# A change to a kernel

A Trainium2 kernel in Tile for eight cores. Each change is traced through the code before it is run; then its result is given, and at the end why.

## The reference

~~~python
import numpy as np
import jax
import jax.numpy as jnp
def _softmax(x, axis=-1):
    return jax.nn.softmax(x, axis=axis)
def _gelu(x):
    return jax.nn.gelu(x, approximate=True)
def _silu(x):
    return jax.nn.silu(x)
def _sigmoid(x):
    return jax.nn.sigmoid(x)
def _layernorm(x, axis=-1, eps=1e-05):
    m = jnp.mean(x, axis=axis, keepdims=True)
    v = jnp.var(x, axis=axis, keepdims=True)
    return (x - m) / jnp.sqrt(v + eps)
def _scatter_add(tgt, idx, src, axis=0):
    return tgt.at[idx].add(src)
def _segment_sum(src, seg, n):
    return jax.ops.segment_sum(src, seg, n)
kernel_name = 'mk_cond_resid_d1_seqx_r2_7e819d'
def setup_float32(seed: int=0):
    np.random.seed(seed)
    _w = jnp.asarray
    def _rec_inputs():
        import jax
        import jax.numpy as jnp
        _rk = jax.random.key(0)
        x = -0.000125 + 0.9999 * jax.random.normal(jax.random.fold_in(_rk, 1), (8, 512, 512), jnp.float32)
        _lenS = 512 - jax.random.randint(jax.random.fold_in(_rk, 7), (8,), 0, max(1, 512 // 4) + 1, jnp.int32)
        _lenS2 = 512 - jax.random.randint(jax.random.fold_in(_rk, 8), (8,), 0, max(1, 512 // 4) + 1, jnp.int32)
        cond_1024 = -0.00493535 + 1.00056 * jax.random.normal(jax.random.fold_in(_rk, 11), (8, 512), jnp.float32)
        return (x, cond_1024)
    x, cond_1024 = _rec_inputs()
    def _L0_cond_setup():
        import jax, jax.numpy as jnp
        import numpy as np
        import math
        N, T, D, H = (64, 256, 512, 512)
        def lstm_forward(x, h0, Wx, Wh, b):
            Hd = h0.shape[1]
            xW = jnp.einsum('ntd,dg->ntg', x, Wx) + b
            c0 = jnp.zeros_like(h0)
            def step(carry, xw_t):
                prev_h, prev_c = carry
                a = xw_t + prev_h @ Wh
                i = jax.nn.sigmoid(a[:, :Hd])
                f = jax.nn.sigmoid(a[:, Hd:2 * Hd])
                o = jax.nn.sigmoid(a[:, 2 * Hd:3 * Hd])
                g = jnp.tanh(a[:, 3 * Hd:])
                next_c = f * prev_c + i * g
                next_h = o * jnp.tanh(next_c)
                return ((next_h, next_c), next_h)
            (_, _), hs = jax.lax.scan(step, (h0, c0), jnp.swapaxes(xW, 0, 1))
            return jnp.swapaxes(hs, 0, 1)
        key = jax.random.key(0)
        k1, k2, k3, k4 = jax.random.split(key, 4)
        x = jax.random.normal(k1, (N, T, D), dtype=jnp.float32)
        h0 = jax.random.normal(k2, (N, H), dtype=jnp.float32)
        Wx = jax.random.normal(k3, (D, 4 * H), dtype=jnp.float32) / math.sqrt(D)
        Wh = jax.random.normal(k4, (H, 4 * H), dtype=jnp.float32) / math.sqrt(H)
        b = jnp.zeros((4 * H,), dtype=jnp.float32)
        return {'x': x, 'h0': h0, 'Wx': Wx, 'Wh': Wh, 'b': b}
    _L0_cond_all = _L0_cond_setup()
    _L0_cond_in = {k: v for k, v in _L0_cond_all.items() if k in ('Wx', 'Wh', 'b')}
    del _L0_cond_all
    return {'x': x, 'cond_1024': cond_1024, 'L0_cond_Wx': _L0_cond_in['Wx'], 'L0_cond_Wh': _L0_cond_in['Wh'], 'L0_cond_b': _L0_cond_in['b']}
def reference_float32(x, cond_1024, L0_cond_Wx, L0_cond_Wh, L0_cond_b):
    import jax
    import jax.numpy as jnp
    def _L0_cond_ref(x, h0, Wx, Wh, b):
        import jax, jax.numpy as jnp
        import numpy as np
        import math
        N, T, D, H = (64, 256, 512, 512)
        def lstm_forward(x, h0, Wx, Wh, b):
            Hd = h0.shape[1]
            xW = jnp.einsum('ntd,dg->ntg', x, Wx) + b
            c0 = jnp.zeros_like(h0)
            def step(carry, xw_t):
                prev_h, prev_c = carry
                a = xw_t + prev_h @ Wh
                i = jax.nn.sigmoid(a[:, :Hd])
                f = jax.nn.sigmoid(a[:, Hd:2 * Hd])
                o = jax.nn.sigmoid(a[:, 2 * Hd:3 * Hd])
                g = jnp.tanh(a[:, 3 * Hd:])
                next_c = f * prev_c + i * g
                next_h = o * jnp.tanh(next_c)
                return ((next_h, next_c), next_h)
            (_, _), hs = jax.lax.scan(step, (h0, c0), jnp.swapaxes(xW, 0, 1))
            return jnp.swapaxes(hs, 0, 1)
        return lstm_forward(x, h0, Wx, Wh, b)
    x = x + _L0_cond_ref(x, cond_1024, L0_cond_Wx, L0_cond_Wh, L0_cond_b)
    return x
_drawn_inputs = setup_float32
def setup_float32(seed=0):
    import zlib
    import numpy as np
    out = dict(_drawn_inputs(seed))
    spreads = {'L0_cond_b': (0.0, 0.1)}
    factors = {}
    for name, (base, spread) in spreads.items():
        noise = np.random.default_rng([zlib.crc32(name.encode()), seed]).standard_normal(out[name].shape)
        drawn = base * np.exp(spread * noise) if base else spread * noise
        out[name] = jnp.asarray(drawn.astype(out[name].dtype))
    for name, factor in factors.items():
        out[name] = (out[name] * factor).astype(out[name].dtype)
    return out
def setup_inputs():
    return {k: jnp.asarray(v).astype(jnp.bfloat16) for k, v in setup_float32(0).items()}
def reference(**inputs):
    out = reference_float32(**{k: v.astype(jnp.float32) for k, v in inputs.items()})
    return jax.tree.map(lambda v: v.astype(jnp.bfloat16), out)
~~~

## The kernel

This version passes the check below.

~~~python
import concourse.bass as bass
import concourse.tile as tile
from concourse import mybir, replica_groups as rg
BF = mybir.dt.bfloat16
F32 = mybir.dt.float32
I32 = mybir.dt.int32
AF = mybir.ActivationFunctionType
OP = mybir.AluOpType
AX = mybir.AxisListType
ET = mybir.EngineType
N, T, D, H = 8, 512, 512, 512
W = 14
L = 10
S = 50
K = W + L
PB = 4
SH = 7
NJ = 52
Q = (0, 1, 3, 2)
PH = (8, 9, 0, 1, 2, 3, 6, 7, 4, 5)
GROUPS = tuple((k,) for k in range(W, K))
THR = 2.0 ** -6
assert K - 1 + L * (S - 1) >= T
def input_shard_spec():
    return {"x": (("core_a", "core_b", "hbm"), None, None)}
def sequential(tc, ins, x, out):
    nc = tc.nc
    cond, Wx, Wh, b = (ins[k] for k in ("cond_1024", "L0_cond_Wx", "L0_cond_Wh", "L0_cond_b"))
    with (
        tc.sbuf_pool(name="sq", bufs=1) as const,
        tc.sbuf_pool(name="sqw", bufs=2) as work,
        tc.psum_pool(name="sqp", bufs=1) as psp,
    ):
        wx = const.tile([128, 4, 2048], BF, name="swx")
        wh = const.tile([128, 4, 2048], BF, name="swh")
        nc.sync.dma_start(out=wx[:], in_=Wx[:, :].rearrange("(k p) c -> p k c", p=128))
        nc.scalar.dma_start(out=wh[:], in_=Wh[:, :].rearrange("(k p) c -> p k c", p=128))
        brow = const.tile([16, 128], BF, name="sbrow")
        nc.sync.dma_start(out=brow[:], in_=b[:].rearrange("(t p) -> t p", p=128))
        crow = const.tile([N, 512], BF, name="scrow")
        nc.scalar.dma_start(out=crow[:], in_=cond[:, :])
        ident = const.tile([128, 128], BF, name="sid")
        nc.gpsimd.memset(ident[:], 0.0)
        nc.gpsimd.affine_select(out=ident[:], in_=ident[:], compare_op=OP.not_equal, fill=1.0,
                                base=0, pattern=[[-1, 128]], channel_multiplier=1)
        pb = psp.tile([128, 16], F32, name="spb")
        nc.tensor.matmul(pb[:], brow[:], ident[0:16, 0:16], start=True, stop=True)
        bT = const.tile([128, 16], F32, name="sbT")
        nc.vector.tensor_copy(bT[:], pb[:])
        def transposed(dst, src):
            pt = psp.tile([128, 4, N], F32, name="spt")
            for k in range(4):
                nc.tensor.matmul(pt[:, k, :], src[:, k * 128 : k * 128 + 128], ident[0:N, 0:N], start=True, stop=True)
            nc.vector.tensor_copy(dst[:], pt[:])
        h = const.tile([128, 4, N], BF, name="sh")
        c = const.tile([128, 4, N], F32, name="sc")
        transposed(h, crow)
        nc.vector.memset(c[:], 0.0)
        with tc.For_i(0, T, 1) as t:
            xr = work.tile([N, D], BF, name="sxr")
            nc.sync.dma_start(out=xr[:], in_=x[:, bass.ds(t, 1), :].rearrange("n t d -> (n t) d"))
            xT = work.tile([128, 4, N], BF, name="sxT")
            transposed(xT, xr)
            ps = psp.tile([128, 16, N], F32, name="sps")
            for u in range(16):
                for k in range(4):
                    nc.tensor.matmul(ps[:, u, :], wx[:, k, u * 128 : u * 128 + 128], xT[:, k, :],
                                     start=(k == 0), stop=False)
                for k in range(4):
                    nc.tensor.matmul(ps[:, u, :], wh[:, k, u * 128 : u * 128 + 128], h[:, k, :],
                                     start=False, stop=(k == 3))
            ga = work.tile([128, 16, N], F32, name="sga")
            nc.vector.tensor_tensor(ga[:], ps[:], bT[:].unsqueeze(2).to_broadcast([128, 16, N]), OP.add)
            gs = work.tile([128, 16, N], F32, name="sgs")
            nc.scalar.activation(gs[:, 0:12], ga[:, 0:12], AF.Sigmoid)
            nc.scalar.activation(gs[:, 12:16], ga[:, 12:16], AF.Tanh)
            nc.vector.tensor_tensor(c[:], gs[:, 4:8], c[:], OP.mult)
            ig = work.tile([128, 4, N], F32, name="sig")
            nc.vector.tensor_tensor(ig[:], gs[:, 0:4], gs[:, 12:16], OP.mult)
            nc.vector.tensor_tensor(c[:], c[:], ig[:], OP.add)
            th = work.tile([128, 4, N], F32, name="sth")
            nc.scalar.activation(th[:], c[:], AF.Tanh)
            nc.vector.tensor_tensor(h[:], gs[:, 8:12], th[:], OP.mult)
            py = psp.tile([N, 4, 128], F32, name="spy")
            for k in range(4):
                nc.tensor.matmul(py[:, k, :], h[:, k, :], ident[:], start=True, stop=True)
            yo = work.tile([N, D], BF, name="syo")
            nc.vector.tensor_tensor(yo[:], py[:].rearrange("p k d -> p (k d)"), xr[:], OP.add)
            nc.scalar.dma_start(out=out[:, bass.ds(t, 1), :].rearrange("n t d -> (n t) d"), in_=yo[:])
def kernel(tc, ins, outs):
    nc = tc.nc
    out = outs[0]
    with (
        tc.sbuf_pool(name="const", bufs=1) as const,
        tc.sbuf_pool(name="work", bufs=3) as work,
        tc.psum_pool(name="pg", bufs=1) as pg,
        tc.psum_pool(name="pp", bufs=4) as pp,
    ):
        with tc.manual_schedule():
            cnt, xall = segments(tc, ins, out, const, work, pg, pp)
        flag = nc.values_load(cnt[:], min_val=0, max_val=1024, skip_runtime_bounds_check_because="a count of 1024 entries")
    with tc.If(flag > 0):
        sequential(tc, ins, xall, out)
def segments(tc, ins, out, const, work, pg, pp):
    nc = tc.nc
    x, cond, Wx, Wh, b = (ins[k] for k in ("x", "cond_1024", "L0_cond_Wx", "L0_cond_Wh", "L0_cond_b"))
    wx = [const.tile([128, 4, 512], BF, name=f"wx{q}") for q in range(4)]
    wh = [const.tile([128, 4, 512], BF, name=f"wh{k}") for k in range(4)]
    xs = const.tile([NJ, L, D], BF, name="xs")
    xT = const.tile([128, L, 4, NJ], BF, name="xT")
    xw1 = const.tile([128, 16, PB, NJ], BF, name="xw1")
    xw2 = [const.tile([128, 16, NJ], BF, name=f"xw2{f}") for f in range(PB, SH)]
    xws = const.tile([128, 16, L - SH, NJ], BF, name="xws")
    wz = const.tile([128, 256], BF, name="wz")
    ident = const.tile([128, 128], BF, name="ident")
    brow = const.tile([16, 128], BF, name="brow")
    crow = const.tile([1, 512], BF, name="crow")
    bT = const.tile([128, 16], F32, name="bT")
    tmp = const.tile([1, 1], F32, name="tmp")
    def psum():
        return pp.tile([128, 512], F32, name="pre")
    def nrow(f):
        return (T - 1 - f) // L + 1
    def wxv(q):
        return Wx[:, Q[q] * 512 : Q[q] * 512 + 512].rearrange("(k p) c -> p k c", p=128)
    def whv(k):
        return Wh[k * 128 : k * 128 + 128, :].rearrange("p (q c) -> p q c", q=4)
    nc.vector.memset(wz[:], 0.0)
    nc.vector.memset(tmp[:], 0.0)
    xo = x[:, :, :].rearrange("o t d -> (o t) d")
    nc.sync.dma_start(out=xs[0:48], in_=xo[0 : 48 * L, :].rearrange("(j f) d -> j f d", f=L))
    nc.sync.dma_start(out=xs[48:51], in_=xo[48 * L : 51 * L, :].rearrange("(j f) d -> j f d", f=L))
    nc.sync.dma_start(out=xs[51:52, 0 : T - 51 * L, :], in_=xo[51 * L : T, :].rearrange("(o f) d -> o f d", o=1))
    nc.scalar.activation(tmp[:], tmp[:], AF.Sigmoid)
    nc.sync.dma_start(out=wx[0][:, :, 0:256], in_=wxv(0)[:, :, 0:256])
    nc.scalar.dma_start(out=brow[:], in_=b[:].rearrange("(t p) -> t p", p=128))
    apid = nc.scalar.partition_id()
    nc.scalar.dma_start(out=crow[:], in_=cond[bass.ds(apid, 1), :])
    nc.sync.dma_start(out=wx[0][:, :, 256:512], in_=wxv(0)[:, :, 256:512])
    for q in (2, 1, 3):
        nc.sync.dma_start(out=wx[q][:], in_=wxv(q))
    for k in range(4):
        nc.sync.dma_start(out=wh[k][:], in_=whv(k))
    pid = nc.partition_id([ET.SP, ET.Activation])
    xloc = nc.dram_tensor("xloc", [T, D], BF)
    xall = nc.dram_tensor("xall", [N, T, D], BF)
    nc.gpsimd.memset(ident[:], 0.0)
    nc.gpsimd.affine_select(out=ident[:], in_=ident[:], compare_op=OP.not_equal, fill=1.0, base=0,
                            pattern=[[-1, 128]], channel_multiplier=1)
    nc.gpsimd.memset(xT[:, PH.index(2) : PH.index(2) + PB - 2, :, NJ - 1 : NJ], 0.0)
    nc.gpsimd.memset(xws[:, :, :, 0:1], 0.0)
    snap_h = const.tile([128, 4, S], BF, name="snap_h")
    snap_c = const.tile([128, 4, S], F32, name="snap_c")
    nseg = {k: min(S, (T - k) // L + 1) for g in GROUPS for k in g}
    widths = [(len(g) - 1) * S + nseg[g[-1]] + (W - 1 if i == 0 else 0) for i, g in enumerate(GROUPS)]
    E0 = len(GROUPS[0]) * S
    xg = [const.tile([w, 512], BF, name=f"xg{i}") for i, w in enumerate(widths[:-2])]
    hist = [const.tile([128, 4, len(g) * S + (W - 1 if i == 0 else 0)], BF, name=f"hist{i}") for i, g in enumerate(GROUPS)]
    ysb = [const.tile([w, 512], BF, name=f"y{i}") for i, w in enumerate(widths)]
    every = [const.tile([w, 8, 512], BF, name=f"every{i}") for i, w in enumerate(widths)]
    for i, g in enumerate(GROUPS[:-2]):
        for par, k in enumerate(g):
            nc.sync.dma_start(out=xg[i][par * S : par * S + nseg[k]],
                              in_=xo[k - 1 : k - 1 + L * (nseg[k] - 1) + 1 : L, :])
        if i == 0:
            nc.sync.dma_start(out=xg[0][E0 : widths[0]], in_=xo[0 : W - 1, :])
    nc.sync.dma_start(out=xloc[:, :], in_=xo)
    flg = const.tile([128, 1], F32, name="flg")
    flgs = const.tile([128, 8], F32, name="flgs")
    dif = const.tile([128, 2, 4, S - 1], F32, name="dif")
    ind = const.tile([128, 8], BF, name="ind")
    ones = const.tile([128, 1], BF, name="ones")
    cntf = const.tile([1, 1], F32, name="cntf")
    cnt = const.tile([1, 1], I32, name="cnt")
    nc.gpsimd.memset(ones[:], 1.0)
    def transposes(fs, eng):
        n, p, r = len(fs), PH.index(fs[0]), min(nrow(f) for f in fs)
        ps = psum()[:, 0 : n * 4 * r].rearrange("p (f k c) -> p f k c", f=n, k=4)
        for i, f in enumerate(fs):
            for k in range(4):
                nc.tensor.matmul(ps[:, i, k], xs[0:r, f, k * 128 : k * 128 + 128], ident[0:r, 0:r], start=True, stop=True)
        eng(xT[:, p : p + n, :, 0:r], ps)
    def vcopy(dst, src):
        nc.vector.tensor_copy(dst, src)
    def acopy(dst, src):
        nc.scalar.copy(dst, src)
    def unit(fs, q):
        n, p, r = len(fs), PH.index(fs[0]), nrow(fs[0])
        ps = psum()[:, 0 : n * 4 * r].rearrange("p (m f c) -> p m f c", m=4, f=n)
        for m in range(4):
            for k in range(4):
                nc.tensor.matmul(ps[:, m], wx[q][:, k, m * 128 : m * 128 + 128], xT[:, p : p + n, k, 0:r],
                                 start=(k == 0), stop=(k == 3))
        return fs, q, ps
    def unit_ev(fs, q, ps):
        for i, f in enumerate(fs):
            r = nrow(f)
            dst = xws[:, q * 4 : q * 4 + 4, f - SH, 1 : 1 + r] if f >= SH else xw2[f - PB][:, q * 4 : q * 4 + 4, 0:r]
            bias = bT[:, q * 4 : q * 4 + 4].unsqueeze(2).to_broadcast([128, 4, r])
            if q == 2:
                nc.vector.scalar_tensor_tensor(dst, ps[:, :, i], 2.0, bias, OP.mult, OP.add)
            else:
                nc.vector.tensor_tensor(dst, ps[:, :, i], bias, OP.add)
    def bulk(q, m):
        u, p, r = q * 4 + m, PH.index(0), NJ
        ps = psum()[:, 0 : PB * r].rearrange("p (f c) -> p f c", f=PB)
        for k in range(4):
            nc.tensor.matmul(ps, wx[q][:, k, m * 128 : m * 128 + 128], xT[:, p : p + PB, k, :],
                             start=(k == 0), stop=(k == 3))
        dst = xw1[:, u, :, 0:r]
        if m % 2:
            nc.scalar.activation(dst, ps, AF.Identity, bias=bT[:, u : u + 1], scale=2.0 if q == 2 else 1.0)
        elif q == 2:
            nc.vector.tensor_scalar(dst, ps, 2.0, bT[:, u : u + 1], OP.mult, OP.add)
        else:
            nc.vector.tensor_scalar(dst, ps, bT[:, u : u + 1], None, OP.add)
    warm = psum()
    for _ in range(15):
        nc.tensor.matmul(warm[:, 0:256], wz[:, 0:128], wz[:], start=True, stop=True)
    transposes([8, 9], acopy)
    transposes([0, 1], vcopy)
    transposes([2, 3], acopy)
    pb = psum()
    nc.tensor.matmul(pb[:, 0:16], brow[:], ident[0:16, 0:16], start=True, stop=True)
    nc.vector.tensor_copy(bT[:, 0:8], pb[:, 0:8])
    nc.vector.tensor_scalar(bT[:, 8:12], pb[:, 12:16], 2.0, None, OP.mult)
    nc.vector.tensor_copy(bT[:, 12:16], pb[:, 8:12])
    transposes([6, 7], vcopy)
    sa = [const.tile([128, 4, S], F32, name=f"sa{q}") for q in range(4)]
    sb = [const.tile([128, 4, 2, S], F32, name=f"sb{q}") for q in range(4)]
    c0 = const.tile([128, 4, S], F32, name="c0")
    h0 = const.tile([128, 4, S], BF, name="h0")
    def early_a(q, f):
        nc.scalar.activation(sa[q][:], xws[:, q * 4 : q * 4 + 4, f - SH, 0:S], AF.Sigmoid)
    def early_b(q):
        nc.scalar.activation(sb[q][:], xws[:, q * 4 : q * 4 + 4, 1:3, 0:S], AF.Sigmoid)
    def scale(k):
        nc.vector.tensor_scalar(wh[k][:, 3], wh[k][:, 3], 2.0, None, OP.mult)
    unit_ev(*unit((8, 9), 0))
    for m in range(4):
        bulk(0, m)
    early_b(0)
    unit_ev(*unit((8, 9), 2))
    unit_ev(*unit((7,), 0))
    unit_ev(*unit((7,), 2))
    early_b(2)
    early_a(0, 7)
    early_a(2, 7)
    bulk(2, 0)
    nc.vector.scalar_tensor_tensor(sb[0][:], sb[2][:], -0.5, sb[0][:], OP.add, OP.mult)
    nc.vector.scalar_tensor_tensor(sa[0][:], sa[2][:], -0.5, sa[0][:], OP.add, OP.mult)
    bulk(2, 1)
    unit_ev(*unit((8, 9), 1))
    early_b(1)
    nc.gpsimd.tensor_tensor(c0[:], sb[1][:, :, 0], sa[0][:], OP.mult)
    nc.gpsimd.tensor_tensor(sa[1][:], c0[:], sb[0][:, :, 0], OP.add)
    nc.gpsimd.tensor_tensor(sa[2][:], sb[1][:, :, 1], sa[1][:], OP.mult)
    nc.gpsimd.tensor_tensor(c0[:], sa[2][:], sb[0][:, :, 1], OP.add)
    for m in range(2, 4):
        bulk(2, m)
    unit_ev(*unit((9,), 3))
    early_a(3, 9)
    for m in range(4):
        bulk(1, m)
    pc = psum()
    for k in range(4):
        nc.tensor.matmul(pc[:, k : k + 1], crow[:, k * 128 : k * 128 + 128], ident[0:1, 0:1], start=True, stop=True)
    nc.scalar.activation(sb[3][:, :, 0], c0[:], AF.Tanh, scale=2.0)
    nc.vector.tensor_copy(h0[:, :, 0:1], pc[:, 0:4].unsqueeze(2))
    scale(0)
    scale(1)
    nc.vector.tensor_tensor(h0[:, :, 1:S], sa[3][:, :, 1:S], sb[3][:, :, 0, 1:S], OP.mult)
    nc.gpsimd.memset(c0[:, :, 0:1], 0.0)
    transposes([4, 5], acopy)
    bulk(3, 0)
    scale(2)
    for m in range(1, 4):
        bulk(3, m)
    scale(3)
    gates = [pg.tile([128, 4, S], F32, name=f"ps{m}") for m in range(4)]
    def xw_add(k, ms=range(4)):
        a, f = divmod(k - 1, L)
        c0 = a + (1 if f >= SH else 0)
        src = xw1[:, :, f] if f < PB else (xw2[f - PB][:] if f < SH else xws[:, :, f - SH])
        src = src.rearrange("p (q m) c -> p q m c", q=4)
        for m in ms:
            nc.tensor.matmul(gates[m][:], ident, src[:, :, m, c0 : c0 + S], start=True, stop=False,
                             skip_group_check=True)
    BLOCKS = ((0, 0), (1, 0), (2, 0), (3, 0), (0, 1), (1, 1), (2, 1), (0, 2), (0, 3), (1, 2), (1, 3), (2, 2), (2, 3),
              (3, 1), (3, 2), (3, 3))
    FIRST = ((0, 0), (1, 0), (0, 1), (1, 1), (2, 0), (2, 1), (3, 0), (0, 2), (0, 3), (1, 2), (1, 3), (2, 2), (2, 3),
             (3, 1), (3, 2), (3, 3))
    def wh_blocks(k, hp):
        for m, kk in BLOCKS if k > 1 else FIRST:
            if k == 1 and kk == 0 and m > 1:
                xw_add(1, (m,))
            for q in range(4):
                nc.tensor.matmul(gates[m][:, q, :], wh[kk][:, Q[q], m * 128 : m * 128 + 128], hp[:, kk, :],
                                 start=False, stop=(kk == 3), skip_group_check=True)
    state = {"h": h0, "c": c0}
    def cell(k, other_work, tail_work=lambda: None):
        cp = state["c"]
        if k == W - 1:
            ht, ct = snap_h, snap_c
        else:
            ct = work.tile([128, 4, S], F32, name="c")
            if k < W:
                ht = work.tile([128, 4, S], BF, name="h")
            else:
                i = [k in g for g in GROUPS].index(True)
                par = GROUPS[i].index(k)
                ht = hist[i][:, :, par * S : par * S + S]
        gs = [work.tile([128, 4, S], F32, name=f"gs{m}") for m in range(4)]
        th = [work.tile([128, S], F32, name=f"th{m}") for m in range(4)]
        ig = [work.tile([128, S], F32, name=f"ig{m}") for m in range(4)]
        fc = [work.tile([128, S], F32, name=f"fc{m}") for m in range(4)]
        def a_gates(m, lo, hi):
            nc.scalar.activation(gs[m][:, lo:hi], gates[m][:, lo:hi], AF.Sigmoid)
        def a_th(m):
            nc.scalar.activation(th[m][:], ct[:, m], AF.Tanh, scale=2.0)
        def v_ig(m):
            nc.vector.scalar_tensor_tensor(ig[m][:], gs[m][:, 2], -0.5, gs[m][:, 0], OP.add, OP.mult)
        def v_add(m):
            nc.vector.tensor_tensor(ct[:, m], fc[m][:], ig[m][:], OP.add)
        def v_h(m):
            nc.vector.tensor_tensor(ht[:, m], gs[m][:, 3], th[m][:], OP.mult)
        a_gates(0, 0, 3)
        a_gates(1, 0, 4)
        a_gates(2, 0, 4)
        a_gates(0, 3, 4)
        a_gates(3, 0, 3)
        for m in range(4):
            nc.gpsimd.tensor_tensor(fc[m][:], gs[m][:, 1], cp[:, m], OP.mult)
        for fn, m in ((v_ig, 0), (v_ig, 1), (v_add, 0), (v_ig, 2), (v_add, 1), (v_ig, 3)):
            fn(m)
        other_work()
        a_th(0)
        a_gates(3, 3, 4)
        for fn, m in ((a_th, 1), (v_h, 0), (v_add, 2)):
            fn(m)
        tail_work()
        for fn, m in ((a_th, 2), (v_add, 3), (a_th, 3), (v_h, 1), (v_h, 2), (v_h, 3)):
            fn(m)
        state["h"], state["c"] = ht, ct
    def y_x(i, lo, hi):
        aa, ff = divmod(GROUPS[i][0] - 1, L)
        yp = psum()
        nc.tensor.matmul(yp[0 : widths[i], lo:hi], ident[0 : widths[i] + aa, aa : aa + widths[i]],
                         xs[0 : widths[i] + aa, ff, lo:hi], start=True, stop=False, skip_group_check=True)
        return yp
    def y_h(i, yp, start, chunks=range(4)):
        for kk in chunks:
            nc.tensor.matmul(yp[0 : widths[i], kk * 128 : kk * 128 + 128], hist[i][:, kk, 0 : widths[i]], ident,
                             start=start, stop=start or kk == chunks[-1], skip_group_check=True)
    def y_store(i, first=0):
        for par, kk in enumerate(GROUPS[i]):
            n = nseg[kk]
            for lo, hi in ((0, 48), (48, n)):
                nc.sync.dma_start(
                    out=out[first:N, kk - 1 + L * lo : kk - 1 + L * (hi - 1) + 1 : L, :].rearrange("n j d -> j n d"),
                    in_=every[i][par * S + lo : par * S + hi, first:N])
        if i == 0:
            nc.sync.dma_start(out=out[:, 0 : W - 1, :].rearrange("n j d -> j n d"),
                              in_=every[i][E0 : widths[i]])
    def y_store_own(i):
        k, n = GROUPS[i][0], nseg[GROUPS[i][0]]
        nc.scalar.dma_start(out=out[0:1, k - 1 : k - 1 + L * (n - 1) + 1 : L, :].rearrange("o j d -> (o j) d"),
                          in_=ysb[i][0:n])
    with tc.collective(replica_groups=[list(range(8))], shared_outs=[flgs[:], xall[:, :, :]] + [e[:] for e in every],
                       sems=len(GROUPS) + 4) as cc:
        def y_send(i):
            return cc.remote_dma_broadcast_einops(every[i][:], ysb[i][:], remote_sem=cc.sems[i],
                                                  repeat="R p f -> S p R f")
        def y_send_first(i, more=lambda: None):
            for arm in tc.SwitchCoreId([ET.Pool], n=128):
                lead = arm.logical - arm.logical % 8
                to = [rg.logical_to_physical_core_id(lead + r, arm.node_id_4) for r in range(8)]
                pa = rg.CoreAddress.from_physical(to[0])
                masks = [rg.get_dma_mask_from_physical(p, to[0]) for p in to]
                if arm.logical > lead:
                    r, mask = arm.logical - lead, masks[arm.logical - lead]
                    parts = 16 // mask.bit_count()
                    cuts = [widths[i] // 2 * p for p in range(parts)] + [widths[i]]
                    for lo, hi in zip(cuts, cuts[1:]):
                        cc.remote_dma(every[i][lo:hi, r, :], ysb[i][lo:hi, :], remote_sem=cc.sems[i],
                                      pid=pa.pnc, routing_id=pa.rid, dma_engine_mask=mask, local_sem=cc.sems[i + 4])
                    cc.wait_inc(cc.sems[i + 4], 16, acquire_for_writing=[ysb[i][:]])
                more()
                if arm.logical == lead:
                    cc.wait_inc(cc.sems[i], 7 * 16, acquire=[every[i][:]])
        def y_recv(i, inc):
            cc.wait_inc(cc.sems[i], inc, acquire=[every[i][:]])
            y_store(i)
        xw_add(1, range(2))
        late = [((f,), q) for f in range(PB, SH) for q in range(4)] + [((7,), 1), ((7,), 3), ((8,), 3)]
        last = {g[-1]: i for i, g in enumerate(GROUPS)}
        pend, incs = {}, {}
        for k in range(1, K):
            hp = state["h"]
            wh_blocks(k, hp)
            def other_work():
                if 2 <= k <= W:
                    e0 = E0 + k - 2
                    nc.gpsimd.tensor_copy(hist[0][:, :, e0 : e0 + 1], hp[:, :, 0:1])
            ev = [unit(*late.pop(0)) for _ in range(3 if k < 3 else 2) if late]
            i = last.get(k - 1)
            if i is not None:
                if k < K - 1:
                    pend[i] = psum()
                y_h(i, pend[i], k < K - 1)
            if k == K - 1:
                ytail = [y_x(i + 1, lo, lo + 256) for lo in (0, 256)]
            def tail_work():
                nc.scalar.copy(ysb[i][:], pend[i][0 : widths[i], 0:512])
            if k == K - 1:
                cell(k, other_work, tail_work)
            else:
                cell(k, other_work)
                xw_add(k + 1)
            if k == K - 2:
                pend[i + 1] = y_x(i + 1, 0, 512)
            for e in ev:
                unit_ev(*e)
            if i is not None:
                if k < K - 1:
                    nc.vector.tensor_tensor(ysb[i][:], pend[i][0 : widths[i]], xg[i][:], OP.add)
                if k < K - 1:
                    incs[i] = y_send(i)
                else:
                    y_send_first(i)
            if k == 4:
                incx = cc.remote_dma_broadcast_einops(xall[:, :, :].flatten(), xloc[:, :].flatten(),
                                                      remote_sem=cc.sems[len(GROUPS) + 1], repeat="R c -> S (R c)")
            i = last.get(k - 2)
            if i is not None and k < K - 1:
                y_recv(i, incs[i])
        fh, fcs = state["h"], state["c"]
        nc.gpsimd.tensor_tensor(dif[:, 1], fcs[:, :, 0 : S - 1], snap_c[:, :, 1:S], OP.subtract)
        i = len(widths) - 1
        for lo, eng in ((0, nc.scalar.copy), (2, nc.vector.tensor_copy)):
            yp = ytail[lo // 2]
            y_h(i, yp, False, range(lo, lo + 2))
            ev = eng(ysb[i][:, lo * 128 : lo * 128 + 256], yp[0 : widths[i], lo * 128 : lo * 128 + 256])
        nc.vector.tensor_tensor(dif[:, 0], fh[:, :, 0 : S - 1], snap_h[:, :, 1:S], OP.subtract)
        nc.vector.tensor_reduce(flg[:], dif[:].rearrange("p a b c -> p (a b c)"), AX.X, OP.max,
                                apply_absolute_value=True)
        def flag_send():
            incs["f"] = cc.remote_dma_broadcast_einops(flgs[:], flg[:], remote_sem=cc.sems[len(GROUPS)], repeat="R p f -> S p (R f)")
        y_send_first(i, flag_send)
        cc.wait_inc(cc.sems[len(GROUPS) + 1], incx, acquire=[xall[:, :, :]])
        cc.wait_inc(cc.sems[i - 2], incs[i - 2], acquire=[every[i - 2][:]])
        with tc.If(pid == 0):
            y_store_own(i - 1)
            y_store(i - 2)
            y_store_own(i)
            y_store(i - 1, 1)
            y_store(i, 1)
        cc.wait_inc(cc.sems[len(GROUPS)], incs["f"], acquire=[flgs[:]])
    nc.vector.tensor_scalar(ind[:], flgs[:], THR, None, OP.is_gt)
    pf = psum()
    nc.tensor.matmul(pf[0:1, 0:8], ones[:], ind[:], start=True, stop=True)
    nc.vector.tensor_reduce(cntf[:], pf[0:1, 0:8], AX.X, OP.add)
    nc.vector.tensor_copy(cnt[:], cntf[:])
    return cnt, xall
~~~

## The check

Each version is built for the chip and then run in the instruction-level simulator with its race detector on. The run must end, and the outputs must be finite and agree with the reference within bounds. A version can fail by a data race, a semaphore race, a deadlock, NaN or inf, wrong values, a read of memory that it has not written, or a refusal by the build. The simulator fills memory that was never written with NaN and refuses most reads of bytes that still belong to an earlier tile. Tile gives a tile its slot at its first write; tiles of one tag take their slots in the order in which the code first writes them, while other ready work may be reordered; a deadlock over slots is found when the kernel is built. The race detector takes semaphore waits and drains, with what follows from them, as order. Queue order serves between TensorE's matmuls and transposes, except in the row-tile case below; on another engine it does not order a compute instruction's write after an earlier compute instruction's read, whatever the distance. It also counts as data races, when nothing orders them, two engines on one PSUM bank and 32-partition quadrant, reads included; two matmuls from different row tiles of one tiling mode into one bank and quadrant; and two Pool instructions in which different Q7 cores both read or both write the same 16 partitions, the cores being counted from each operand's start partition. A wait on an engine's compute instruction covers its earlier compute instructions. Most reads of SBUF or PSUM bytes last written under another tensor's name are refused, padding included.

## Change 1, to the kernel above

~~~diff
--- before.py
+++ after.py
@@ -298,7 +298,7 @@
                 nc.tensor.matmul(gates[m][:, q, :], wh[kk][:, Q[q], m * 128 : m * 128 + 128], hp[:, kk, :],
                                  start=False, stop=(kk == 3), skip_group_check=True)
     state = {"h": h0, "c": c0}
-    def cell(k, other_work, tail_work=lambda: None):
+    def cell(k, other_work, tail_work=lambda half: None):
         cp = state["c"]
         if k == W - 1:
             ht, ct = snap_h, snap_c
@@ -338,9 +338,10 @@
         a_gates(3, 3, 4)
         for fn, m in ((a_th, 1), (v_h, 0), (v_add, 2)):
             fn(m)
-        tail_work()
+        tail_work(0)
         for fn, m in ((a_th, 2), (v_add, 3), (a_th, 3), (v_h, 1), (v_h, 2), (v_h, 3)):
             fn(m)
+        tail_work(1)
         state["h"], state["c"] = ht, ct
     def y_x(i, lo, hi):
         aa, ff = divmod(GROUPS[i][0] - 1, L)
@@ -405,20 +406,18 @@
             ev = [unit(*late.pop(0)) for _ in range(3 if k < 3 else 2) if late]
             i = last.get(k - 1)
             if i is not None:
-                if k < K - 1:
-                    pend[i] = psum()
+                pend[i] = psum() if k < K - 1 else y_x(i, 0, 512)
                 y_h(i, pend[i], k < K - 1)
             if k == K - 1:
                 ytail = [y_x(i + 1, lo, lo + 256) for lo in (0, 256)]
-            def tail_work():
-                nc.scalar.copy(ysb[i][:], pend[i][0 : widths[i], 0:512])
+            def tail_work(half):
+                lo = 256 * half
+                nc.scalar.copy(ysb[i][:, lo : lo + 256], pend[i][0 : widths[i], lo : lo + 256])
             if k == K - 1:
                 cell(k, other_work, tail_work)
             else:
                 cell(k, other_work)
                 xw_add(k + 1)
-            if k == K - 2:
-                pend[i + 1] = y_x(i + 1, 0, 512)
             for e in ev:
                 unit_ev(*e)
             if i is not None:
~~~

### Trace

1. The diff by hunk.
 - `cell` signature: the default `tail_work` now takes one argument, `half`. No buffer is touched.
 - In `cell`: `tail_work()` becomes `tail_work(0)` in the same place, and `tail_work(1)` is added after the last `v_h`. This touches the ACT queue, `ysb[i]` and `pend[i]`.
 - In the k loop: `pend[i]` at k = K-1 is now made by `y_x(i, 0, 512)` just before `y_h`. This touches the pool tag "pre", `ident` and `xs`.
 - `tail_work(half)` copies 256 columns from `256 * half`.
 - The block `if k == K - 2: pend[i + 1] = y_x(i + 1, 0, 512)` is removed.

2. Constants. W = 14, L = 10, K = 24, and GROUPS is (14,) to (23,), ten groups. `last` maps 14 to 0 and 23 to 9. The loop runs k = 1 to 23. At k = 22, `i = last.get(21)` is 7. At k = 23, `i = last.get(22)` is 8. The removed block therefore built `pend[8]` at k = 22, and the new expression builds `pend[8]` at k = 23. The key is the same, and no reader of `pend[8]` lies between the two places: at k = 22 only `pend[7]` is read.

3. Arguments of the default callable. For k = 1 to 22 `cell(k, other_work)` takes the default, which is now called twice with one argument and returns None. At k = 23 the local `tail_work(half)` is passed. Its free names `i` and `pend` are looked up at the call: `i` is 8 there, since it is reassigned only after the cell and its value at k = 23 was set before. Both calls see 8.

4. Operands of the moved `y_x(8, 0, 512)`. `divmod(21, 10)` gives aa = 2, ff = 1. `nseg[22] = min(50, 490 // 10 + 1) = 50`, so the width is 50. The matmul takes `ident[0:52, 2:52]` and `xs[0:52, 1, 0:512]` into [50, 512] fp32, one 2 KiB bank. Row 51 of `xs` has only `0 : T - 51 * L`, which is f = 0 and 1, written. f = 1 is inside. Output row r gets `xs[r + 2, 1]`, that is time 10(r+2)+1 = 21+10r, which is k-1 for k = 22. The value is right and every byte is written.

5. Do the "pre" slots still rotate without a cycle? The list `late` has 12 + 3 = 15 units: three at k = 1, three at k = 2, and the remaining nine two at a time until k = 7. Beyond that only the y tiles take slots. First writes used to be pend7 (k = 22), pend8 (k = 22), ytail0, ytail1. They are now pend7 (k = 22), pend8 (k = 23), ytail0, ytail1: the same order over four slots. pend8 replaces pend4, read by the DVE add at k = 19. ytail0 and ytail1 replace pend5 and pend6, read at k = 20 and 21. `pf` later replaces pend7, read at k = 22. Every earlier reader stands before the new writer in the program, so nothing waits on something later.

6. Accumulation bits. At k = 23 `y_x` has `start=True` over all 512 columns of the bank, then `y_h(8, pend[8], False)` issues four matmuls with `start=False` on columns 0:128 to 384:512, M = 50. Both cover quadrants 0 and 1. The Trainium skill's PSUM page says that a first matmul clears the bank on the written quadrants and sets the bits of its columns, and that later ones without the flag add. Between them no other start reaches this bank: the ytail starts come after and sit in two other banks. The sum x + h is complete. Row positions: `y_x` has 52 rows from partition 0 and `y_h` 128 rows from partition 0, so no two different row tiles of one mode write the bank.

7. Does `y_h` read finished data? `hist[8]` is written by the four `v_h` of k = 22, ahead of `y_h` in the program. `wh_blocks(23, hp)`, which reads the same tile, stands even before it. The dependency is on named tiles.

8. Can the half copy read while PE still writes the other half of the bank? `tail_work(0)` reads columns 0:256, which only the first two `y_h` chunks and `y_x` wrote, while chunks 2 and 3 write 256:512 of the same bank and quadrants. A wait on chunk 1 alone would be a PSUM collision. All four chunks are traced before `cell`, however, and the tile framework serialises a same-bank pair of two engines within one tensor, whatever the columns. Copy 0 hence waits for chunk 3. Copy 1 is later on ACT and reads after the same matmuls. No later PE instruction writes pend8: the ytail matmuls have their own banks.

9. The two copies against other engines. The DVE work of the cell's tail reads `gates`-derived SBUF tiles, not pend8. Gates are in four separate pg banks. ACT with DVE on one bank: in the k = 23 tail ACT reads pend8 alone, and the pend7 add on DVE is in another slot. The final ytail copies by ACT and DVE are on separate banks, as their two y_x calls give.

10. Destination coverage. `ysb[8]` is [50, 512] BF16. Halves 0:256 and 256:512 write every element once and do not overlap. Readers are `y_send_first(8)` on the Pool queue and `y_store_own(8)` on the ACT queue. Both come after `cell(23)` returns, so both copies precede them in the trace. Arms for cores 1 to 7 send rows `cuts[0]` to 50 of all 512 columns. The dependency must cover copy 1, the later one on the same engine. A wait on it also covers copy 0. The own store is inside `tc.If(pid == 0)` and depends on the same tile.

11. Could `tail_work(1)` close a cycle? ACT order is now a_th(1), copy 0, a_th(2), a_th(3), copy 1. a_th(3) waits for v_add(3) on DVE, which waits for fc and ig, none of which needs copy 1. v_h(1..3) wait for th only. Copy 1 waits for PE chunks that need `hist[8]`. Pool's send waits for copy 1. PE's later `y_h(9, ...)` waits for v_h on DVE, not for Pool. The `dif` subtraction on Pool comes after the send's arms, as in the printed order, and the send's counts, 16 on `sems[12]` and 7*16 on `sems[8]`, are untouched. There is no cycle.

12. Semaphores: no `cc` line changes, and the remote increments per core are the same. The removed block carried no wait on remote data. It only started a PE group. SBUF and PSUM totals do not grow.

13. Weighing. The riskiest new access is the copy of columns 0:256 out of a bank in which chunks 2 and 3 may still be written. The bank-level dependency between PE and ACT closes it, with all matmuls traced first. The moved `y_x` keeps slot order, operands and start flag. Nothing certain or possible remains, so the forecast is a pass.

Verdict before the run: it passes the check (chance of passing: 94 in 100).

### Result

The version passed the check.

## Why change 1 passed

A near version gave wrong values:

~~~text
AssertionError: relative error 2.426345e-01 > 2e-2
assert 0.24263453027814177 < 0.02
~~~

From that version to this one:

~~~diff
--- before.py
+++ after.py
@@ -299,5 +299,5 @@
                                  start=False, stop=(kk == 3), skip_group_check=True)
     state = {"h": h0, "c": c0}
-    def cell(k, other_work, tail_work=lambda: None):
+    def cell(k, other_work, tail_work=lambda half: None):
         cp = state["c"]
         if k == W - 1:
@@ -339,11 +339,12 @@
         for fn, m in ((a_th, 1), (v_h, 0), (v_add, 2)):
             fn(m)
-        tail_work()
+        tail_work(0)
         for fn, m in ((a_th, 2), (v_add, 3), (a_th, 3), (v_h, 1), (v_h, 2), (v_h, 3)):
             fn(m)
+        tail_work(1)
         state["h"], state["c"] = ht, ct
-    def y_x(i, lo, hi, yp=None):
+    def y_x(i, lo, hi):
         aa, ff = divmod(GROUPS[i][0] - 1, L)
-        yp = psum() if yp is None else yp
+        yp = psum()
         nc.tensor.matmul(yp[0 : widths[i], lo:hi], ident[0 : widths[i] + aa, aa : aa + widths[i]],
                          xs[0 : widths[i] + aa, ff, lo:hi], start=True, stop=False, skip_group_check=True)
@@ -406,13 +407,11 @@
             i = last.get(k - 1)
             if i is not None:
-                if k < K - 1:
-                    pend[i] = psum()
-                else:
-                    y_x(i, 320, 512, pend[i])
+                pend[i] = psum() if k < K - 1 else y_x(i, 0, 512)
                 y_h(i, pend[i], k < K - 1)
             if k == K - 1:
                 ytail = [y_x(i + 1, lo, lo + 256) for lo in (0, 256)]
-            def tail_work():
-                nc.scalar.copy(ysb[i][:], pend[i][0 : widths[i], 0:512])
+            def tail_work(half):
+                lo = 256 * half
+                nc.scalar.copy(ysb[i][:, lo : lo + 256], pend[i][0 : widths[i], lo : lo + 256])
             if k == K - 1:
                 cell(k, other_work, tail_work)
@@ -420,8 +419,4 @@
                 cell(k, other_work)
                 xw_add(k + 1)
-            if k == K - 3:
-                pend[i + 2] = y_x(i + 2, 0, 160)
-            if k == K - 2:
-                y_x(i + 1, 160, 320, pend[i + 1])
             for e in ev:
                 unit_ev(*e)
~~~

The change moves the x term of `pend[8]` to k = 23 and keeps it as one matmul: `y_x(i, 0, 512)` with `start=True`, followed by four `y_h` matmuls with `start=False`. The rule is from the Trainium skill's PSUM page: a first matmul clears the written-bits of the whole 2 KiB bank on its quadrants, not only of its own columns, and a later matmul without the flag overwrites wherever the bit is clear.

The near version filled the same bank in three starts: `y_x(i + 2, 0, 160)`, `y_x(i + 1, 160, 320, pend[i + 1])` and `y_x(i, 320, 512, pend[i])`. The last start cleared the bits of columns 0 to 319, so `y_h` overwrote x there and added h to x only in 320 to 511. Estimated size: 50 of 512 time rows times 320 of 512 columns is 0.061 of the output, whose root is 0.247. The printed 0.2426 fits an output that lacks x there. The message names no location.

`ytail` also uses two starts, but each call takes its own `psum()` tile and so its own bank. The split copies are safe because all four `y_h` chunks are traced before `cell`, and PE and ACT accesses to one bank within a tensor are serialised.

The trace in hindsight. Step 6 decided it: one start over all 512 columns, then adds, with no other start in that bank. Step 8 rightly closed the copy of half a bank. Step 5's slot order recounts correctly: `pend[8]` takes the slot of `pend[4]`, the two tails those of `pend[5]` and `pend[6]`, and `pf` that of `pend[7]`.

Step 11 has one false phrase, "v_h(1..3) wait for th only": `v_h` reads `gs[m][:, 3]` as well as `th[m]`. Those gates are issued on ACT before both copies, so no cycle follows.

The pass settles the doubts about collision, slot order and the late second copy for the simulator. The chip was not run.

To carry over. When a PSUM preload is moved or split, count the `start=True` matmuls that reach one bank and quadrant before the accumulating ones: each start clears the bits of all columns, so earlier pieces are overwritten by the adds that follow.
